# A change to a kernel

A Trainium2 kernel in raw Bass. Each change is traced through the code before it is run; then its result is given, and at the end why.

## The inputs

From the reference program:

~~~python
kernel_name = 'mk_xattn_ffn_d2_seqx_r4_99bfd0'
~~~

The reference program's inputs, by name, type and shape:

~~~text
x: float32 [8, 256, 256]
ctx_1024: float32 [8, 256, 256]
L0_xattn_in_proj_w: float32 [768, 256]
L0_xattn_in_proj_b: float32 [768]
L0_xattn_out_w: float32 [256, 256]
L0_xattn_out_b: float32 [256]
L0_ffn_router_w: float32 [16, 256]
L0_ffn_gate_up_w: float32 [16, 256, 512]
L0_ffn_down_w: float32 [16, 256, 256]
L0_ffn_shared_gate_w: float32 [512, 256]
L0_ffn_shared_up_w: float32 [512, 256]
L0_ffn_shared_down_w: float32 [256, 512]
L1_xattn_Wq: float32 [256, 256]
L1_xattn_bq: float32 [256]
L1_xattn_Wk: float32 [256, 256]
L1_xattn_bk: float32 [256]
L1_xattn_Wv: float32 [256, 256]
L1_xattn_bv: float32 [256]
L1_xattn_Wo: float32 [256, 256]
L1_xattn_bo: float32 [256]
L1_ffn_W_router: float32 [256, 8]
L1_ffn_b_router: float32 [8]
L1_ffn_W1: float32 [8, 256, 1024]
L1_ffn_b1: float32 [8, 1024]
L1_ffn_W2: float32 [8, 1024, 256]
L1_ffn_b2: float32 [8, 256]
~~~

## The kernel

This version passes the check below. Parts that the changes do not touch are left out, as marked.

~~~python
from contextlib import ExitStack
import concourse.bass as bass
from concourse import mybir
def xattn_moe_program(nc, a, out):
    F32, BF16, F16 = mybir.dt.float32, mybir.dt.bfloat16, mybir.dt.float16
    U32, I32 = mybir.dt.uint32, mybir.dt.int32
    ALU, ACT, AX = mybir.AluOpType, mybir.ActivationFunctionType, mybir.AxisListType
    ds = bass.ds
    P = 128
    N, D = a["x"].shape
    T = N // P
    KD = D // P
# ... lines 13 to 15 left out
    H, HD = 16, 16
# ... lines 17 to 21 left out
    SHIFT = 32768.0
# ... lines 23 to 30 left out
    SPREAD = [[0, 1, 3, 4, 4], [0, 2, 3, 4, 5, 7, 8]]
# ... lines 32 to 36 left out
    WCOL = [KD * UPW[l] + HK[l] * D for l in range(2)]
# ... lines 38 to 46 left out
    with ctx:
        def sb(name, shape, dt=F32):
            return ctx.enter_context(nc.sbuf_tensor(name, shape, dt))
        def sem(name):
            return ctx.enter_context(nc.semaphore(name))
# ... lines 52 to 54 left out
        xn_d = [dram(f"xn_d{l}", (N, D), F32) for l in range(2)]
        y_d = dram("y_d", (NS[0] * P, D), F32)
        x_res = sb("x_res", [P, T, D])
        consts = sb("consts", list(a["consts"].shape))
        ident, ltri, ones = consts[:, 0:P], consts[:, P:2 * P], consts[:, 2 * P:3 * P]
# ... lines 60 to 63 left out
        k_stack, q_stack = (arena[:, w:w + 8192].bitcast(F16).rearrange("p (h t) -> p h t", h=H // 2) for w in (0, 8192))
# ... lines 65 to 79 left out
        y_got = [arena[:, w:w + 2 * TC * D].rearrange("p (i t d) -> p i t d", i=2, t=TC) for w in (20480, 22528, 33024, 36608)]
        probs = [arena2[:, 1024 * i:1024 * (i + 1)] for i in range(4)]
        sh_hid = [arena2[:, 2048 * u:2048 * (u + 1)].rearrange("p (m t) -> p m t", m=SHB) for u in range(2)]
        v_all = arena3[:, 0:T * H * V1].rearrange("p (t h c) -> p t h c", t=T, h=H)
# ... lines 84 to 86 left out
        bvo = sb("bvo", [P, 2, D])
        att = sb("att", [P, D])
        attT = sb("attT", [P, KD, P])
        router_w = sb("router_w", [P, KD, 16])
        router_b = sb("router_b", [P, 16])
        turned_in = [arena4[:, 512:768], arena4[:, 768:1024], att[:], attT[:].rearrange("p k t -> p (k t)")]
# ... lines 93 to 109 left out
        sh_down = xnT_buf[:, 0:1024].rearrange("p (k n) -> p k n", k=SHB)
        place = lambda l, q: arena[:, q * PCOL[l]:(q + 1) * PCOL[l]]
        FIRST0 = 2
        ORDER = [[(q - FIRST0) % PIECES for q in range(PIECES)], [11, 0, 1, 2, 3, 10, 12, 6, 8, 15, 9, 13, 7, 14, 4, 5]]
        staged0 = [arena4[:, 1536 * ((q + 2) % 3):1536 * ((q + 2) % 3 + 1)] for q in range(PIECES)]
        raw_a, raw_b = arena4[:, 0:2048], arena4[:, 2048:4096]
        att_w = sb("att_w", [P, 4, KD, D])
        wv, wo = att_w[:, 2], att_w[:, 3]
        STAGE1 = "a b x a p8 p9 w p15 b x p14 a t w x b".split()
        LANDED1 = "a b x a t w w ahead b x ahead a t w x b".split()
        stages1 = {"a": raw_a, "b": raw_b, "x": xn_buf[:], "t": xnT_buf[:], "w": att_w[:].rearrange("p w k d -> p (w k d)")}
        staged1 = [place(1, int(e[1:])) if e[0] == "p" else stages1[e] for e in STAGE1]
        staged = [staged0, staged1]
        EARLY1 = 4
        up_home = sb("up_home", [P, 2, KD, D])
        sh_homes = [[att_w[:, 0], att_w[:, 1]], [up_home[:, 0], up_home[:, 1]]]
        sh_parts = [[home.bitcast(F16) for home in of] for of in sh_homes]
        SPLIT = [4, 5, 6, 7, 8, 10, 12]
        BY_DVE = [q for q in range(PIECES) if q not in SPLIT]
        wqk = [arena4[:, 2048:3072].rearrange("p (w k d) -> p w k d", w=2, k=KD), up_home[:]]
        bqk_raw, bqk = sb("bqk_raw", [P, 2, KD]), sb("bqk", [P, 2, KD])
        far = arena4[0:16, 3072:3584].bitcast(F16)
        stats = sb("stats", [P, TC, 6])
        mean_var = sb("mean_var", [P, TC, 2])
        var_eps, std, rstd = (sb(n, [P, TC]) for n in ("var_eps", "std", "rstd"))
        neg_max = [sb(f"neg_max{u}", [P, H]) for u in range(2)]
        neg_maxT = sb("neg_maxT", [H, P], F16)
        att_raw = arena[:, 20480:20992]
        inv_den = sb("inv_den", [P, H, 1])
        logits = sb("logits", [P, T, 16])
        top = sb("top", [P, T, 8])
        top_i = sb("top_i", [P, T, 8], U32)
        idx_f = sb("idx_f", [P, 2, T, 1])
        scratch = [arena[:, 16896:19456], arena[:, 14336:16384]]
        hots = [[scratch[l][:, T * NE[l] * i:T * NE[l] * (i + 1)] for i in range(6)] for l in range(2)]
        over2 = [scratch[l][:, T * NE[l] * 6:(T * 6 + 16) * NE[l]].rearrange("p (e c) -> p e c", c=16) for l in range(2)]
        tiles_e, end0, end1, base = (sb(n, [P, 16]) for n in ("tiles_e", "end0", "end1", "base"))
        slot_f = sb("slot_f", [P, 2, T])
        slot = sb("slot", [P, 2, T], I32)
        le2 = [scratch[l][:, (T * 6 + 16) * NE[l]:(T * 6 + 16 + NS[l]) * NE[l]].rearrange("p (s e) -> p s e", e=NE[l]) for l in range(2)]
        exp_f = sb("exp_f", [P, 48])
        expert = sb("expert", [P, 48], I32)
        packed_f = sb("packed_f", [P, 48])
        packed = sb("packed", [P, 48], I32)
        gates = sb("gates", [P, T, 2])
        gap = sb("gap", [P, T])
        iota_b, pcol = sb("iota_b", [P, P], F16), sb("pcol", [P, 1])
        minus = sb("minus", [P, P], F16)
        inv_val = sb("inv_val", [P, 2 * T, 2], F16)
        gate_two = sb("gate_two", [P, 2 * T, 2], F16)
        tile_col = sb("tile_col", [P, 2, 2 * T], I32)
        pad = [sb(f"pad{l}", [P, 48]) for l in range(2)]
        at_f = sb("at_f", [P, 48])
        get_i, put_i = sb("get_i", [P, 48], I32), sb("put_i", [P, 48], I32)
        slot_gate = sb("slot_gate", [P, 48])
        bank = ctx.enter_context(nc.psum_tensor("bank", [P, 8, 512], F32))
        trT = bank[:, 0:2]
# ... lines 167 to 173 stand in the diff
        posP, cntP = bank[:, 4], bank[:, 5]
        invP, gateP = cntP, posP
        sgP, suP = [bank[:, 0], bank[:, 1]], [bank[:, 2], bank[:, 3]]
        sdP = bank[:, 6:8]
        lowP = [bank[:, 0:2], bank[:, 2:4]]
        upP = [bank[:, 2 * u:2 * u + 2] for u in range(2)]
        yP = [bank[:, 4 + u, 0:D] for u in range(2)]
        rowsTP = [bank[:, 6 + u, 0:D] for u in range(2)]
        once = {n: sem(n) for n in ("consts_in", "ones_set", "far_set", "far_in", "w_in", "wqk_in", "wqk_ready", "gates_ready", "cnt_mm", "iota_ready", "bias_step", "sum_in")}
        x_in = [sem(f"x_in{c}") for c in range(min(NC, 2))]
        def block_sems(l):
            names = """var_ready sd_ready xn_ready bo_added k_mm v_mm tr_mm q_mm k_hi xT_ready q_hi
                kparts_ready qparts_ready v_ready chunk_step
                max_mm max_read nmt_mm nm_ready shift_in sc_mm exp_done pv_mm raw_ready ott_mm norm_step
                norm_done at_mm atT_ready op_mm x_att
                r_mm lg_ready xn_kept
                step routed
                w_hi w_lo xt_mm rows_hi rowsT_ready up_mm hid_a hidT_ready dn_mm y_ready x_ffn""".split()
            s = {n: sem(f"{n}_{l}") for n in names}
            s["k_in"], s["q_in"] = ([sem(f"{n}_in{u}_{l}") for u in range(2)] for n in "kq")
            s["ctx_in"] = [sem(f"ctx_in{u}_{l}") for u in range(1 if l else 2)]
            if l == 0:
                s["hid_v"] = sem("hid_v_0")
            else:
                s["y_step"] = sem("y_step_1")
                s["half_mm"], s["half_low"] = sem("half_mm_1"), sem("half_low_1")
            s["w_staged"] = {u: sem(f"w_staged_{u}_{l}") for u in ("a b x t w ahead".split() if l else range(3))}
            for n in ("rows_in",) + (("b1_in", "b2_in") if l else ("gathered",)):
                s[n] = [sem(f"{n}{u}_{l}") for u in range(2)]
            s["y_stored"] = [sem(f"y_stored{u}_{l}") for u in range(RESULTS[l])]
            return s
        B = [block_sems(l) for l in range(2)]
        sh = {n: sem(f"sh_{n}") for n in ("w_in", "gu_mm", "act", "hid", "d_mm", "x", "p_hi", "p_lo")}
        class Steps:
            def __init__(self, eng, s, start=0):
                self.eng, self.sem, self.start, self.n = eng, s, start, 0
            def then(self, ins):
                self.n += 1
                ins.then_inc(self.sem, 1)
                self.eng.wait_ge(self.sem, self.start + self.n)
        def low_done(eng, q):
            if q in SPLIT:
                eng.wait_ge(B[1]["half_low"], 2 * (SPLIT.index(q) + 1))
            else:
                eng.wait_ge(B[1]["w_lo"], BY_DVE.index(q) + 1)
        def after(eng, s, count):
            if not (isinstance(count, int) and count <= 0):
                eng.wait_ge(s, count)
        def in_pairs(eng, n, step):
            step(0, 0)
            step(1, 1)
            with eng.Fori(1, n // 2) as j:
                for u in range(2):
                    step(j * 2 + u, u)
        def in_chunks(step):
            for c in range(NC):
# ... lines 230 to 246 left out
        def least(x, top):
            return min(x, top) if isinstance(x, int) else x
# ... lines 249 to 264 left out
        def place_shift(queue, l, i):
            s = B[l]
            queue.wait_ge(s["nm_ready"], i + 1)
            for g in range(2):
                queue.dma_start(q_stack[64 * g + KR:64 * g + KR + 1, :, ds(i * P, P)],
                                neg_maxT[8 * g:8 * g + 8]).then_inc(s["shift_in"], 16)
# ... lines 271 to 277 left out
        def load_attention_weights(queue, l):
# ... lines 279 to 285 left out
            for i in range(2):
                queue.dma_start(bvo[:, i], a[f"bvo{l}"][i:i + 1, :].to_broadcast([P, D])).then_inc(once["w_in"], 16)
# ... lines 288 to 295 left out
        def _(sp):
# ... lines 297 to 380 left out
            def load_biases():
                s, S = B[1], NS[1]
                sp.wait_ge(s["routed"], 3)
                def step(i, u):
# ... lines 385 to 388 left out
                    sp.dma_start(b2_row[u], a["exp_b2"][ds(e, 1)].to_broadcast([P, D])).then_inc(s["b2_in"][u], 16)
# ... lines 390 to 425 left out
        def _(pe):
            mm, tr = nc.tensor.matmul, nc.tensor.transpose
            def keep_running(to, n, cols):
                for _ in range(n):
                    mm(to[:, 0:cols], ident, consts[:, 0:cols], start=True, stop=True)
            def project(l):
# ... lines 432 to 434 left out
                def keys(c):
# ... lines 436 to 440 left out
                    for m in range(KD):
                        for k in range(KD):
                            last = mm(kP[:, m], wk[:, k, m * P:(m + 1) * P], ctxT[:, k, c * CW:(c + 1) * CW], start=k == 0, stop=k == KD - 1)
                    last.then_inc(s["k_mm"], 1)
                def turn_tokens(c, u):
                    if l == 0 and c == NC - 1:
                        pe.wait_ge(s["xT_ready"], c)
                        keep_running(trT[:, 0], 3, 3 * P)
                    pe.wait_ge(s["xn_ready"], c + 1)
                    after(pe, s["xT_ready"], c)
                    for t in range(TC):
                        for k in range(KD):
                            last = tr(trT[:, k, t * P:(t + 1) * P], xn[u][:, t, k * P:(k + 1) * P], ident)
                    last.then_inc(s["tr_mm"], 1)
                def values(c):
                    after(pe, s["v_ready"], c)
                    for t in range(TC):
                        for k in range(KD):
                            last = mm(vP[:, t // 2, (t % 2) * D:(t % 2 + 1) * D], ctxT[:, k, c * CW + t * P:c * CW + (t + 1) * P], wv[:, k],
                                      start=k == 0, stop=k == KD - 1)
                    last.then_inc(s["v_mm"], 1)
                def queries(c, u):
# ... lines 463 to 466 left out
                    for m in range(KD):
                        for k in range(KD):
                            last = mm(qP[:, m], wq[:, k, m * P:(m + 1) * P], xnT[u][:, k], start=k == 0, stop=k == KD - 1)
                    last.then_inc(s["q_mm"], 1)
                def output_bias():
                    pe.wait_ge(once["w_in"], (l + 1) * W_IN)
                    for k in range(KD):
                        last = tr(bank[:, 7, k * P:(k + 1) * P], bvo[:, 0, k * P:(k + 1) * P], ident)
                    last.then_inc(once["bias_step"], 1)
                    pe.wait_ge(once["bias_step"], l * 5 + 2)
                    for k in range(KD):
                        last = mm(bank[:, 6, 0:D], att[:, k * P:(k + 1) * P], wo[:, k], start=k == 0, stop=k == KD - 1)
                    last.then_inc(once["bias_step"], 1)
                if l == 0:
                    pe.wait_ge(once["consts_in"], 16)
                    mm(bank[:, 6, 0:P], ones, ltri, start=True, stop=True)
                    mm(bank[:, 7, 0:1], ltri, ones[:, 0:1], start=True, stop=True).then_inc(once["cnt_mm"], 1)
# ... lines 484 to 514 left out
                    queries(1, 1)
                    turn_tokens(2, 0)
                    queries(2, 0)
                    turn_tokens(3, 1)
                    first_maxima(l, 0, 2)
                    queries(NC - 1, 1)
                    first_maxima(l, 2, 8)
                    turn_first(l)
            def first_maxima(l, lo, hi):
                s, KW = B[l], KV[l]
                HM = H // (4 * KW)
                if lo == 0:
                    pe.wait_ge(s["xT_ready"], NC)
                    stacked(pe, s["k_in"], 0)
                    stacked(pe, s["q_in"], 0)
                for m in range(lo, hi):
                    if l and m >= 2:
                        if m == 2:
                            pe.wait_ge(s["v_ready"], NC)
                        keep_running(spare, 5 if m == 2 else 1, 3 * P if m == 2 else 2 * P)
                    after(pe, s["max_read"], m - 1)
                    for hh in range(HM):
                        h = m * HM + hh
                        last = mm(mx[m % 2][:, hh * KW * P:(hh + 1) * KW * P], q_stack[group_rows(h, KR), at(h), 0:P],
                                  k_stack[group_rows(h, KR), at(h), 0:KW * P], start=True, stop=True)
                    last.then_inc(s["max_mm"], 1)
            def turn_first(l):
                s = B[l]
                if l:
                    keep_running(spare, 2, P)
                pe.wait_ge(s["max_read"], 4 * KV[l])
                tr(mx[0][0:H, 0:P], neg_max[0][:], ident).then_inc(s["nmt_mm"], 1)
            def attend(l):
                s = B[l]
                KW = KV[l]
                NM = 4 * KW
                HM = H // NM
                NP = 2 * KW
                keys = lambda i: i * P if KW == 1 else (i // 2) * (2 * P)
                def maxima(i, lo, hi):
                    if lo == 0:
                        stacked(pe, s["k_in"], i // TC)
                        stacked(pe, s["q_in"], i // TC)
                    for m in range(lo, hi):
                        if isinstance(i, int) and i == 1:
                            if l == 0 and m == 0:
                                pe.wait_ge(s["v_ready"], NC)
                            if l == 0 and m == 2:
                                keep_running(spare, 5, 3 * P)
                            elif m:
                                keep_running(spare, 1, 2 * P)
                        after(pe, s["max_read"], i * NM + m - 1)
                        for hh in range(HM):
                            h = m * HM + hh
                            last = mm(mx[m % 2][:, hh * KW * P:(hh + 1) * KW * P], q_stack[group_rows(h, KR), at(h), ds(i * P, P)],
                                      k_stack[group_rows(h, KR), at(h), ds(keys(i), KW * P)], start=True, stop=True)
# ... lines 571 to 577 stand in the diff
                    if p == 0:
                        if i == 0:
                            pe.wait_ge(once["far_in"], (l + 1) * 2 * 16)
                        pe.wait_ge(s["shift_in"], (i + 1) * 2 * 16)
                    after(pe, s["exp_done"], i * NP + p - 1)
                    for hh in (0, 4, 1, 5, 2, 6, 3, 7):
                        h = half * 8 + hh
                        last = mm(sc[p % 2][:, hh // 4, (hh % 4) * P:(hh % 4 + 1) * P], k_stack[group_rows(h, KR + 1), at(h), ds(keys(i) + kv * P, P)],
                                  q_stack[group_rows(h, KR + 1), at(h), ds(i * P, P)], start=True, stop=True)
                    last.then_inc(s["sc_mm"], 1)
                def values(i, u, half):
                    if half == 0:
                        after(pe, s["raw_ready"], i)
                    pe.wait_ge(s["exp_done"], i * NP + (half + 1) * KW)
                    for hh in range(8):
                        h = half * 8 + hh
                        j, g = h % 4, h // 4
                        for kv in range(KW):
                            pr = probs[2 * u + half] if KW == 1 else probs[half * KW + kv]
                            last = mm(attP[32 * j:32 * j + V1, g * P:(g + 1) * P], v_all[:, i // KW * KW + kv, h], pr[:, hh * P:(hh + 1) * P],
                                      start=kv == 0, stop=kv == KW - 1)
                    last.then_inc(s["pv_mm"], 1)
                def turn_back(i):
                    pe.wait_ge(s["raw_ready"], i + 1)
                    after(pe, s["x_att"], i)
                    pe.wait_ge(s["nm_ready"], least(i + 3, T))
                    for g in range(4):
                        last = tr(misc[:, g * P:(g + 1) * P], att_raw[:, g * P:(g + 1) * P], ident)
                    last.then_inc(s["ott_mm"], 1)
                def turn_attention(i):
                    pe.wait_ge(s["norm_done"], i + 1)
                    for k in range(KD):
                        last = tr(misc[:, k * P:(k + 1) * P], att[:, k * P:(k + 1) * P], ident)
                    last.then_inc(s["at_mm"], 1)
# ... lines 612 to 618 stand in the diff
                    if left > 0:
                        turn_maxima(i + 1, 1 - u)
                    for p in range(NP):
                        scores(i, p)
                        if left > 1:
                            maxima(i + 2, SPREAD[l][p], SPREAD[l][p + 1])
                        if first:
                            keep_running(attP, 1, 2 * P)
                        if p == 0 and isinstance(i, int) and 13 <= i < 13 + (1 if l else FIRST0):
                            keep_running(spare, 2, 2 * P)
                        if p == 0 and not first:
                            turn_back(i - 1)
                        if p == max(NP - 2, 1) and not first:
                            turn_attention(i - 1)
                    values(i, u, 0)
                    if left > 1:
                        maxima(i + 2, SPREAD[l][NP], SPREAD[l][NP + 1])
                    if not first:
                        project_out(i - 1)
                    if left > 1:
                        maxima(i + 2, SPREAD[l][NP + 1], NM)
                    values(i, u, 1)
                pe.wait_ge(s["nm_ready"], 1)
                maxima(1, 0, NM)
                pe.wait_ge(s["kparts_ready"], NC)
                pe.wait_ge(s["v_ready"], NC)
                pe.wait_ge(s["qparts_ready"], NC)
                pe.wait_ge(once["bias_step"], (l + 1) * 5)
                for i in range(T):
                    step(i, i % 2)
                turn_back(T - 1)
                turn_normal(l, 0)
                turn_attention(T - 1)
                project_out(T - 1)
            def turn_normal(l, c):
                s = B[l]
                pe.wait_ge(s["xn_ready"], NC + c + 1)
                pe.wait_ge(s["xT_ready"], NC + c)
                for t in range(TC):
                    for k in range(KD):
                        last = tr(trR[:, k, t * P:(t + 1) * P], xn_all[l][c][:, t, k * P:(k + 1) * P], ident)
                last.then_inc(s["tr_mm"], 1)
            def route(l):
                s, E = B[l], NE[l]
                def score(c, u):
                    if l:
                        keep_running(bank[:, 2], 2, 2 * P)
                    pe.wait_ge(s["xT_ready"], NC + c + 1)
                    after(pe, s["lg_ready"], c - 1)
                    if c == 1:
                        pe.wait_ge(s["x_att"], T)
                    for t in range(TC):
                        for k in range(KD):
                            turned = (xnT if l else xnf)[u][:, k, t * P:(t + 1) * P]
                            last = mm(rP[u][:, t * E:(t + 1) * E], turned, router_w[:, k, 0:E], start=k == 0, stop=k == KD - 1)
                    last.then_inc(s["r_mm"], 1)
                for c in range(NC):
                    score(c, c % 2)
                    if c + 1 < NC:
                        turn_normal(l, c + 1)
                    if l == 0:
                        shared_up(0, c)
            def dispatch(l):
                s, E = B[l], NE[l]
                hot = hots[l][2]
                pe.wait_ge(s["routed"], 2)
                mm(posP[:, 0:T * E], ltri, hot[:, 0:T * E], start=True, stop=True)
                mm(cntP[:, 0:T * E], ones, hot[:, 0:T * E], start=True, stop=True).then_inc(once["cnt_mm"], 1)
            def take_high(q, half):
# ... lines 688 to 691 left out
                for b in range(2):
                    cols = slice((2 * half + b) * 512, (2 * half + b + 1) * 512)
                    mm(lowP[half][:, b], ident, staged1[q][:, cols], start=True, stop=False)
                    last = mm(lowP[half][:, b], minus[:], high[:, cols], start=False, stop=True)
                last.then_inc(s["half_mm"], 1)
            def invert(l):
# ... lines 698 to 705 left out
                for i in range(2 * T):
                    last = mm(invP[:, 0:2 * S], inv_col[l][:, i], inv_two[l][:, i].rearrange("p v s -> p (v s)"), start=i == 0, stop=i == 2 * T - 1)
                last.then_inc(once["cnt_mm"], 1)
                if l:
# ... lines 710 to 713 left out
                    for i in range(2 * T):
                        last = mm(gateP[:, 0:2 * S], inv_col[l][:, i], inv_two[l][:, i].rearrange("p v s -> p (v s)"), start=i == 0, stop=i == 2 * T - 1)
# ... lines 716 to 718 left out
            def shared_up(c, m):
# ... lines 720 to 722 left out
                for w, to in ((0, sgP), (1, suP)):
                    for n, (part, x) in enumerate(PASSES):
                        for k in range(KD):
                            last = mm(to[m % 2], sh_parts[w][part][:, k, m * P:(m + 1) * P], xs[c][x][:, k],
                                      start=n == 0 and k == 0, stop=n == len(PASSES) - 1 and k == KD - 1)
                    last.then_inc(sh["gu_mm"], 1)
            def shared_down(c, u):
# ... lines 730 to 734 left out
                for t in range(TC):
                    for k in range(SHB):
                        last = mm(sdP[:, t // 2, (t % 2) * D:(t % 2 + 1) * D], sh_hid[u][:, k, t * P:(t + 1) * P], sh_down[:, k],
                                  start=k == 0, stop=k == SHB - 1)
                last.then_inc(sh["d_mm"], 1)
            def experts(l):
# ... lines 741 to 762 left out
                def find_second(e, k):
                    for part in range(2):
                        pe.lower_ap(wts_bytes[:, ds(e + place_of(1, part, k * D), 2 * D)].bitcast(F16))
# ... lines 766 to 784 left out
                def turn_rows(i, u):
                    for k in range(KD):
                        last = tr(rowsTP[u][:, k * P:(k + 1) * P], rows[l][u][:, k * P:(k + 1) * P], ident)
# ... lines 788 to 795 left out
                def first_product(e, u, n):
                    m, (w, x), k = n // (len(PASSES) * KD), PASSES[n // KD % len(PASSES)], n % KD
                    last = mm(upP[u][:, m // (UB // 2), m % (UB // 2) * P:(m % (UB // 2) + 1) * P],
# ... lines 799 to 805 left out
                def second_product(e, u, n):
                    k, (w, x) = n // len(PASSES), PASSES[n % len(PASSES)]
                    last = mm(yP[u], hidT[u][x][:, k], weights(e, 1, w, k * D, D), start=n == 0, stop=n == n_second - 1)
                    if n == n_second - 1:
                        last.then_inc(s["dn_mm"], 1)
                def step(i, w):
                    left, u = S - 1 - i if isinstance(i, int) else S, 1 - w % 2
                    first = isinstance(i, int) and i == 0
                    if w == 0:
                        loaded[:] = experts_of(0, QUAD + 1) if first else experts_of(i - 1, min(QUAD, left) + 2)
                    e = loaded[w - 1 if isinstance(i, int) and i < QUAD else w] if not first else None
                    e_next = loaded[w + 1 if isinstance(i, int) and i < QUAD else w + 2] if left > 0 else None
                    if left > 0:
                        may_multiply(i + 1)
                    if left > 1:
# ... lines 821 to 827 left out
                    for n in range(n_second):
                        second_product(e, u, n)
                        if left > 0:
# ... lines 831 to 838 left out
                if l:
                    low_done(pe, PIECES - 2)
                    keep_running(bank[:, 4], 3, 3 * P)
# ... lines 842 to 879 left out
        def _(act):
# ... lines 881 to 887 left out
            def project(l):
# ... lines 889 to 916 left out
                def output_bias():
                    act.wait_ge(once["bias_step"], l * 5 + 1)
                    fn(att[:], bank[:, 7, 0:D], ACT.Copy).then_inc(once["bias_step"], 1)
# ... lines 920 to 961 left out
            def attend(l):
# ... lines 963 to 965 left out
                def step(i, u):
# ... lines 967 to 986 left out
                    fn(att_raw, attP, ACT.Copy).then_inc(s["raw_ready"], 1)
                def copy_attention(i):
                    act.wait_ge(s["at_mm"], i + 1)
                    after(act, s["op_mm"], i)
                    fn(attT[:].rearrange("p k t -> p (k t)"), misc[:, 0:D], ACT.Copy).then_inc(s["atT_ready"], 1)
# ... lines 992 to 1093 left out
            def experts0():
# ... lines 1095 to 1102 left out
                def gate(i, u):
                    act.wait_ge(s["up_mm"], 2 * i + 1)
                    after(act, s["hid_v"], i - 1)
                    fn(gate_act[u], upP[u][:, 0, 0:D], ACT.Silu, scale=1 / WS).then_inc(s["hid_a"], 1)
# ... lines 1107 to 1140 left out
        def _(dve):
# ... lines 1142 to 1144 left out
            def normalise(l, c, u, chain, n, free):
# ... lines 1146 to 1151 left out
                v.tensor_scalar(var_eps[:], mean_var[:, :, 1], EPS, None, ALU.add).then_inc(B[l]["var_ready"], 1)
# ... lines 1153 to 1155 left out
                for t in range(TC):
                    last = v.tensor_scalar(xn[u][:, t], x_res[:, ds(c * TC + t, 1)].rearrange("p o d -> p (o d)"),
                                           mean_var[:, t, 0:1], rstd[:, t:t + 1], ALU.subtract, ALU.mult)
                last.then_inc(B[l]["xn_ready"], 1)
            def project(l):
                s = B[l]
                def cut_rest(parts, f, bias, s_ready):
                    for m in range(KD):
                        last = v.scalar_tensor_tensor(out=parts[:, 1, m], in0=f[:, m], scalar=bias[:, m:m + 1], in1=parts[:, 0, m],
                                                      op0=ALU.add, op1=ALU.subtract)
# ... lines 1166 to 1182 left out
                def output_bias():
                    dve.wait_ge(once["bias_step"], l * 5 + 3)
                    v.tensor_tensor(bvo[:, 1], bank[:, 6, 0:D], bvo[:, 1], ALU.add).then_inc(once["bias_step"], 1)
                if l == 0:
                    prepare(0, 0)
                    keys(0)
                    output_bias()
                    for c in range(NC - 1):
                        if c:
                            keys(c)
                        prepare(c + 1, 1 - c % 2)
                        queries(c)
                        if c == NC - 3:
                            shared_low(0)
                            shared_low(1)
                    first_maxima(l, 0, 2)
                    keys(NC - 1)
                    first_maxima(l, 2, 4)
                    keep_first(l)
                else:
                    keys(0)
                    output_bias()
                    prepare(0, 0, lambda: keys(1))
                    prepare(1, 1, lambda: keys(2))
                    prepare(2, 0, lambda: queries(0))
                    keys(3)
                    prepare(3, 1, lambda: queries(1))
                    queries(2)
                    first_maxima(l, 0, 2)
                queries(NC - 1)
                dve.wait_ge(s["qparts_ready"], NC)
                v.memset(attP, 0.0).then_inc(once["bias_step"], 1)
                if l:
                    first_maxima(l, 2, 8)
                    keep_first(l)
            def first_maxima(l, lo, hi):
                s, KW = B[l], KV[l]
                HM = H // (4 * KW)
                for m in range(lo, hi):
                    dve.wait_ge(s["max_mm"], m + 1)
                    v.tensor_reduce(neg_max[0][:, column(m * HM):column(m * HM) + 2 * HM - 1:2], mx[m % 2].rearrange("p (h k) -> p h k", h=HM),
                                    AX.X, ALU.max, negate=True).then_inc(s["max_read"], 1)
            def keep_first(l):
                dve.wait_ge(B[l]["nmt_mm"], 1)
                v.tensor_scalar(neg_maxT[:], mx[0][0:H, 0:P], 1 / SHIFT, None, ALU.mult).then_inc(B[l]["nm_ready"], 1)
            def attend(l):
                s = B[l]
                KW = KV[l]
                NM = 4 * KW
                HM = H // NM
                def maxima(i, u, lo, hi):
                    after(dve, s["nmt_mm"], i - 1)
                    for m in range(lo, hi):
                        dve.wait_ge(s["max_mm"], i * NM + m + 1)
                        v.tensor_reduce(neg_max[u][:, column(m * HM):column(m * HM) + 2 * HM - 1:2], mx[m % 2].rearrange("p (h k) -> p h k", h=HM),
                                        AX.X, ALU.max, negate=True).then_inc(s["max_read"], 1)
                def keep_maxima(i):
                    dve.wait_ge(s["nmt_mm"], i + 1)
                    after(dve, s["shift_in"], i * 2 * 16)
                    v.tensor_scalar(neg_maxT[:], misc[0:H, 0:P], 1 / SHIFT, None, ALU.mult).then_inc(s["nm_ready"], 1)
                def divide(i):
                    dve.wait_ge(s["ott_mm"], i + 1)
                    sums = misc.rearrange("p (h c) -> p h c", c=32)
                    v.reciprocal(inv_den[:], sums[:, :, HD:V1]).then_inc(s["norm_step"], 1)
                    dve.wait_ge(s["norm_step"], i + 1)
                    after(dve, s["at_mm"], i)
                    v.tensor_tensor(att[:].rearrange("p (h d) -> p h d", h=H), sums[:, :, 0:HD],
                                    inv_den[:].to_broadcast([P, H, HD]), ALU.mult).then_inc(s["norm_done"], 1)
# ... lines 1251 to 1257 stand in the diff
                    if left > 0:
                        keep_maxima(i + 1)
                    if left > 1:
                        maxima(i + 2, u, 0, SPREAD[l][1])
                    if not first:
                        divide(i - 1)
                    if left > 1:
                        maxima(i + 2, u, SPREAD[l][1], SPREAD[l][2 * KW + 1])
                    if isinstance(i, int) and i == 1:
                        dve.wait_ge(s["bo_added"], NC)
                    if not first:
                        add(i - 1)
                    if left > 1:
                        maxima(i + 2, u, SPREAD[l][2 * KW + 1], NM)
                    if isinstance(i, int) and i < 2:
                        return
                    if left > 1:
                        measure(early_stats[:, ds(i - 2, 1)].rearrange("p o n -> p (o n)"), i - 2)
                    else:
                        measure(stats[:, 1 - left], i - 2)
                    if isinstance(i, int) and 12 <= i < 12 + (1 if l else FIRST0):
                        cut_low(l, i - 12)
                    if left == 1:
                        chain.n = EARLY + 1
                        dve.wait_ge(chain.sem, chain.start + chain.n)
                        for t in range(EARLY):
                            last = v.bn_aggr(early_mean_var[:, t], early_stats[:, t])
                        chain.then(last)
                        v.tensor_scalar(early_var, early_mean_var[:, :, 1], EPS, None, ALU.add).then_inc(s["var_ready"], 1)
                    if left == 0:
                        chain.n += 1
                        dve.wait_ge(s["sd_ready"], NC + 1)
                        chain.then(v.reciprocal(early_rstd, early_std))
                        if l:
                            dve.wait_ge(s["sc_mm"], T * 2 * KW)
                        for c in range(NC - 1):
                            apply(c, early_mean_var[:, c * TC:(c + 1) * TC], early_rstd[:, c * TC:(c + 1) * TC])
                            if c == 0:
                                divide(T - 1)
                def measure(to, i):
                    dve.wait_ge(s["x_att"], i + 1)
                    v.bn_stats(to, x_res[:, ds(i, 1)].rearrange("p o d -> p (o d)")).then_inc(chain.sem, 1)
                def apply(c, of, r):
                    for t in range(TC):
                        last = v.tensor_scalar(xn_all[l][c][:, t], x_res[:, c * TC + t], of[:, t, 0:1], r[:, t:t + 1], ALU.subtract, ALU.mult)
                    last.then_inc(s["xn_ready"], 1)
                maxima(1, 1, 0, NM)
                in_all_pairs(dve, T, step, 2)
                add(T - 1)
                measure(stats[:, 2], T - 2)
                measure(stats[:, 3], T - 1)
                chain.n += 2
                dve.wait_ge(chain.sem, chain.start + chain.n)
                for t in range(TC):
                    last = v.bn_aggr(mean_var[:, t], stats[:, t])
                chain.then(last)
                v.tensor_scalar(var_eps[:], mean_var[:, :, 1], EPS, None, ALU.add).then_inc(s["var_ready"], 1)
                dve.wait_ge(s["sd_ready"], NC + 2)
                chain.then(v.reciprocal(rstd[:], std[:]))
                apply(NC - 1, mean_var, rstd)
            def route(l):
                s, E = B[l], NE[l]
                chain = routing[l]
                def step(c, u):
# ... lines 1322 to 1329 left out
                    v.tensor_tensor(logits[:, ds(c * TC, TC), 0:E], rP[u][:, 0:TC * E].rearrange("p (t e) -> p t e", t=TC),
                                    router_b[:, 0:E].rearrange("p (o e) -> p o e", o=1).to_broadcast([P, TC, E]),
                                    ALU.add).then_inc(s["lg_ready"], 1)
# ... lines 1333 to 1340 left out
            def dispatch(l):
# ... lines 1342 to 1360 left out
                v.tensor_tensor(ha, h1, h2, ALU.add).then_inc(s["routed"], 1)
# ... lines 1362 to 1370 left out
                for d in STEPS(T):
                    v.tensor_copy(dst[:, 0:d], src[:, 0:d])
                    chain.then(v.tensor_tensor(dst[:, d:T], src[:, d:T], src[:, 0:T - d], ALU.add))
# ... lines 1374 to 1381 left out
                for d in STEPS(E):
                    v.tensor_copy(dst[:, 0:d], src[:, 0:d])
                    chain.then(v.tensor_tensor(dst[:, d:E], src[:, d:E], src[:, 0:E - d], ALU.add))
# ... lines 1385 to 1394 left out
                for k in range(1, QUAD + 2):
                    chain.then(v.scalar_tensor_tensor(out=packed_f[:, 0:S - k], in0=exp_f[:, k:S], scalar=float(E ** k),
                                                      in1=packed_f[:, 0:S - k], op0=ALU.mult, op1=ALU.add))
# ... lines 1398 to 1405 left out
                chain.then(v.tensor_scalar(base[:, 0:E], base[:, 0:E], float(P), None, ALU.mult))
                chain.then(v.tensor_tensor(other, run, cn, ALU.subtract))
                chain.then(v.tensor_tensor(other, other, over_t(base[:, 0:E]), ALU.add))
                chain.then(v.tensor_tensor(other, posP[:, 0:T * E].rearrange("p (t e) -> p t e", t=T), other, ALU.add))
                for i, h in enumerate((h1, h2)):
                    chain.then(v.tensor_tensor(cn, h, other, ALU.mult))
                    chain.then(v.reduce_sum(slot_f[:, i], cn, axis=AX.X))
                v.tensor_copy(slot[:], slot_f[:]).then_inc(s["routed"], 1)
                if l == 1:
# ... lines 1415 to 1418 left out
                    chain.then(v.tensor_scalar(slot_f[:, 0], gap[:], 1.0, None, ALU.add))
                    chain.then(v.reciprocal(gates[:, :, 0], slot_f[:, 0]))
                    chain.then(v.tensor_tensor(gates[:, :, 1], gates[:, :, 0], gap[:], ALU.mult))
# ... lines 1422 to 1429 left out
            def inverse_values(l, values):
                n, S = 2 * T, NS[l]
                return v.tensor_tensor(inv_two[l], inv_one[l].rearrange("p i (o s) -> p i o s", o=1).to_broadcast([P, n, 2, S]),
                                       values[:].rearrange("p i (v o) -> p i v o", o=1).to_broadcast([P, n, 2, S]), ALU.mult)
# ... lines 1434 to 1460 left out
            def inverse_read(l):
# ... lines 1462 to 1464 left out
                v.tensor_scalar(pad[0][:, 0:S], tile_of, 0.0, pcol[:], ALU.is_equal, ALU.mult)
                if l:
                    v.tensor_scalar(pad[1][:, 0:S], tile_of, 0.0, float(N), ALU.is_equal, ALU.mult)
                chain.then(v.tensor_scalar(at_f[:, 0:S], tile_of, float(P), None, ALU.mult))
                chain.then(v.tensor_tensor(at_f[:, 0:S], at_f[:, 0:S], p_of, ALU.add))
                chain.then(v.tensor_tensor(put_i[:, 0:S], at_f[:, 0:S], pad[0][:, 0:S], ALU.add))
                last = v.tensor_scalar(get_i[:, 0:S], put_i[:, 0:S], N - 1, None, ALU.bitwise_and)
                if l:
                    chain.then(last)
                    last = v.tensor_tensor(put_i[:, 0:S], get_i[:, 0:S], pad[1][:, 0:S], ALU.add)
                last.then_inc(s["routed"], 1)
            def shared_low(w):
                dve.wait_ge(sh["p_hi"], w + 1)
                v.scalar_tensor_tensor(out=sh_parts[w][1], in0=(sh_gate, sh_up)[w], scalar=WS, in1=sh_parts[w][0],
                                       op0=ALU.mult, op1=ALU.subtract).then_inc(sh["p_lo"], 1)
# ... lines 1480 to 1482 left out
            def shared_hidden(c, m):
# ... lines 1484 to 1487 left out
                v.tensor_tensor(sh_hid[c % 2][:, m], suP[m % 2], sh_act[:, (m % 2) * 512:(m % 2 + 1) * 512], ALU.mult).then_inc(sh["hid"], 1)
            def shared_add(c):
                dve.wait_ge(sh["d_mm"], c + 1)
                x = x_res[:, ds(c * TC, TC)].rearrange("p (b t) d -> p b (t d)", b=2)
                v.scalar_tensor_tensor(out=x, in0=sdP, scalar=1 / WS, in1=x, op0=ALU.mult, op1=ALU.add).then_inc(sh["x"], 1)
            def cut_low(l, q):
# ... lines 1494 to 1496 left out
                v.scalar_tensor_tensor(out=low, in0=staged[l][q], scalar=WS, in1=high, op0=ALU.mult, op1=ALU.subtract).then_inc(s["w_lo"], 1)
# ... lines 1498 to 1507 left out
            def keep_result(l, i, w):
# ... lines 1509 to 1511 left out
                if l == 0:
                    v.tensor_scalar(y_rows[w], yP[u], 1 / (WS * HS[0]), None, ALU.mult).then_inc(s["y_ready"], 1)
                else:
                    dve.wait_ge(s["b2_in"][u], (i // 2 + 1) * 16)
                    v.scalar_tensor_tensor(out=y_rows[u], in0=yP[u], scalar=1 / (WS * HS[1]), in1=b2_row[u],
                                           op0=ALU.mult, op1=ALU.add).then_inc(s["y_step"], 1)
                    dve.wait_ge(s["y_step"], i + 1)
                    v.tensor_scalar(y_rows[u], y_rows[u], slot_gate[:, ds(i, 1)], None, ALU.mult).then_inc(s["y_ready"], 1)
            def experts(l):
                s, S = B[l], NS[l]
                def hidden0(i, u):
# ... lines 1523 to 1525 left out
                    v.scalar_tensor_tensor(out=hid[:, 0:D], in0=upP[u][:, 1, 0:D], scalar=HS[0] / WS, in1=gate_act[u],
                                           op0=ALU.mult, op1=ALU.mult).then_inc(s["hid_v"], 1)
                    dve.wait_ge(s["hid_v"], i + 1)
                    after(dve, s["dn_mm"], i - 1)
                    hidden_parts(0, hid[:, 0:D], [hidT[u][part][:, 0:KD].rearrange("p k t -> p (k t)") for part in range(2)], i)
# ... lines 1531 to 1555 left out
            def combine(l, g):
# ... lines 1557 to 1560 left out
                for i in range(2):
                    for t in range(g * T // GROUPS, (g + 1) * T // GROUPS):
                        last = v.scalar_tensor_tensor(out=x_res[:, t], in0=y_got[g][:, i, t - g * TC], scalar=gates[:, t, i:i + 1],
                                                      in1=x_res[:, t], op0=ALU.mult, op1=ALU.add)
# ... lines 1565 to 1570 left out
            v.tensor_scalar(minus[:], ident, -1 / WS, None, ALU.mult)
            dve.wait_ge(once["cnt_mm"], 1)
            v.tensor_copy(iota_b[:], bank[:, 6, 0:P]).then_inc(once["iota_ready"], 1)
            v.tensor_copy(pcol[:], bank[:, 7, 0:1]).then_inc(once["iota_ready"], 1)
# ... lines 1575 to 1604 left out
        def _(pool):
# ... lines 1606 to 1615 left out
            pool.memset(far, SHIFT).then_inc(once["far_set"], 1)
            for l in range(2):
# ... lines 1618 to 1624 left out
                def add_bias(c, u):
                    pool.wait_ge(s["xn_ready"], c + 1)
                    x = x_res[:, ds(c * TC, TC)]
                    pool.tensor_tensor(x, x, bvo[:, 1:2].to_broadcast([P, TC, D]), ALU.add).then_inc(s["bo_added"], 1)
                in_pairs(pool, NC, add_bias)
                def keep_sum(c):
                    pool.wait_ge(s["x_att"], (c + 1) * TC)
# ... lines 1632 to 1640 left out
                S = NS[l]
# ... lines 1642 to 1651 left out
                def put(i):
                    pool.wait_ge(s["y_ready"], i + 1)
                    after(pool, s["y_stored"][1 - i % 2], (i + 1) // 2 * 16)
                    pool.indirect_dma_start(out, bass.IndirectOffsetOnAxis(ap=put_i[:, i:i + 1], axis=0),
                                            y_rows[i % 2], None, bounds_check=N - 1, oob_is_err=False, compute_op=ALU.add).then_inc(s["y_stored"][i % 2], 16)
# ... lines 1657 to 1665 left out
                if l == 0:
                    pool.wait_ge(s["dn_mm"], S)
                    pool.memset(far, SHIFT).then_inc(once["far_set"], 1)
# ... lines 1669 to 1708 left out
~~~

## The check

Each version is built for the chip and then run in the instruction-level simulator with its race detector on. The run must end, and the outputs must be finite and agree with the reference within bounds. A version can fail by a data race, a semaphore race, a deadlock, NaN or inf, wrong values, a read of memory that it has not written, or a refusal by the build. The simulator fills memory that was never written with NaN and refuses most reads of bytes that still belong to an earlier tile.

## Change 1, to the kernel above

~~~diff
--- before.py
+++ after.py
@@ -167,7 +167,7 @@
         kP, vP, qP = bank[:, 2:4], bank[:, 4:6], bank[:, 6:8]
         mx = [bank[:, 0], bank[:, 1]]
         sc = [bank[:, 2:4], bank[:, 4:6]]
-        attP, misc = bank[:, 6], bank[:, 7]
+        attP, misc, projP = bank[:, 6], bank[:, 7], bank[:, 7, D:2 * D]
         spare = bank[:, 4]
         rP = [bank[:, 6], bank[:, 7]]
         trR = bank[:, 4:6]
@@ -571,7 +571,6 @@
                         last.then_inc(s["max_mm"], 1)
                 def turn_maxima(i, u):
                     pe.wait_ge(s["max_read"], (i + 1) * NM)
-                    after(pe, s["x_att"], i - 2)
                     tr(misc[0:H, 0:P], neg_max[u][:], ident).then_inc(s["nmt_mm"], 1)
                 def scores(i, p):
                     half, kv = p // KW, p % KW
@@ -612,7 +611,7 @@
                 def project_out(i):
                     pe.wait_ge(s["atT_ready"], i + 1)
                     for k in range(KD):
-                        last = mm(misc[:, 0:D], attT[:, k], wo[:, k], start=k == 0, stop=k == KD - 1)
+                        last = mm(projP, attT[:, k], wo[:, k], start=k == 0, stop=k == KD - 1)
                     last.then_inc(s["op_mm"], 1)
                 def step(i, u):
                     first, left = isinstance(i, int) and i == 0, T - 1 - i if isinstance(i, int) else T
@@ -1251,7 +1250,7 @@
                 def add(i):
                     dve.wait_ge(s["op_mm"], i + 1)
                     x = x_res[:, ds(i, 1)].rearrange("p o d -> p (o d)")
-                    v.tensor_tensor(x, misc[:, 0:D], x, ALU.add).then_inc(s["x_att"], 1)
+                    v.tensor_tensor(x, projP, x, ALU.add).then_inc(s["x_att"], 1)
                 chain = routing[l]
                 def step(i, u):
                     first, left = isinstance(i, int) and i == 0, T - 1 - i if isinstance(i, int) else T
~~~

### Trace

1. Hunks in order.
 - `projP = bank[:, 7, D:2 * D]` is added beside `misc = bank[:, 7]`, in the same 2 KiB bank.
 - `turn_maxima` loses `after(pe, s["x_att"], i - 2)` and still writes `misc[0:H, 0:P]`.
 - `project_out` writes `projP` instead of `misc[:, 0:D]`, and still increments `op_mm`.
 - `add` (DVE) reads `projP`, and still waits on `op_mm` and increments `x_att`.

2. Shapes. `trT` uses two banks as KD planes and `attT` is [P, KD, P], so KD = 2 and D = 256. `projP` is columns 256 to 511 of bank 7, 1 KiB per partition, ending exactly at the bank's end. The matmul output is fp32, 256 columns, in one bank. DVE reads one PSUM input and one SBUF input. All of this is legal.

3. Who writes `projP` before `add` reads it? `project_out(i)` writes all 256 columns with k=0 start and k=1 stop, then increments `op_mm`; `add(i)` waits `op_mm >= i+1`. The producer and reader were moved together. The last tile is also served, by `project_out(T - 1)` and `add(T - 1)`.

4. Could `turn_back` overwrite unread `projP`? It writes misc columns 0 to 511, but `after(pe, s["x_att"], i)` remains. For turn_back(i-1) it requires x_att >= i-1, so add(i-2) has finished. That closes. `project_out` follows `norm_done` and `atT_ready`, so DVE's division and ACT's attT copy have read the bank.

5. Do the accumulate bits suffer? The transpose in `turn_maxima` comes after both matmuls of the previous projection in PE order, and no group is open across it. A cleared bit leaves data alone, so the sum in `projP` survives.

6. Does anything replace the removed wait? The transpose writes columns 0 to 127 of bank 7 on partitions 0 to 15; `add` reads columns 256 to 511 on all partitions. Bytes are disjoint, bank and first quadrant are shared. The Trainium skill's PSUM page says any two engines on one bank × quadrant at once collide, even at disjoint columns. An order is therefore still needed.

7. Block 1 first. SPREAD[1] ends in 8, so KW = 2 and NM = 8. DVE step i-1 runs add(i-2), then `maxima(i + 2, u, SPREAD[l][2 * KW + 1], NM)`, which for tile i+1 is m = 7. PE's turn_maxima(i+1) waits `max_read >= (i+2)*8`, and this last increment follows the add on DVE's FIFO. Block 1 stays ordered.

8. Block 0. SPREAD[0] = [0, 1, 3, 4, 4], KW = 1, NM = 4, NP = 2. `SPREAD[l][2 * KW + 1]` is SPREAD[0][3] = 4, so the maxima after `add` cover 4 to 4: none. The middle call covers m = 1 to 3 before `add`. So max_read is complete before the add.

9. First trip by hand, l = 0. DVE step 1: keep_maxima(2), maxima(3) m=0, divide(0), maxima(3) m=1..3 bringing max_read to 16, wait `bo_added`, add(0). PE step 1: project_out(0), no more maxima, values(1, 1, 1). PE step 2: turn_maxima(3) waits max_read >= (3+1)*4 = 16 and issues the transpose into bank 7. The old wait here was x_att >= 1, exactly add(0). Now add(0) may be held by `bo_added` or still reading.

10. Middle trip, i = 8: turn_maxima(9) waits max_read >= 40, which DVE reaches in step 7 before add(6). The removed wait asked x_att >= 7. On the last such trip, i = T-2, tile T-1 has the same shape.

11. Could another wait order them? `values(i-1, u, 1)` waits `exp_done >= 2*i`, from ACT; its printed inputs are scores and shifts. The shift for tile i-1 comes from an earlier keep_maxima. turn_back(i-2) in PE step i-1 waits nm_ready >= i+1, which is keep_maxima(i) at the start of DVE step i-1, before add(i-2). `norm_done` is divide(i-2), also before it. ACT's step is partly left out, but no printed wait reaches the add. The eight value matmuls give time between them, not an order.

12. The tail: route's `if c == 1: pe.wait_ge(s["x_att"], T)` still protects rP[1] in bank 7 from add(T-1). That one closes.

13. Forecast: values and semaphore counts hold, and block 1 is ordered through max_read. In block 0 the PE transpose into bank 7 is unordered with DVE's read of the same bank and quadrant, from turn_maxima(3) against add(0) onward. This should be reported as a PSUM bank conflict; the remaining doubt is whether disjoint columns are flagged where timing separates them.

Verdict before the run: it fails with a data race (chance of passing: 27 in 100).

### Result

The version failed with a data race.

~~~text
PsumBankConflict: PSUM bank conflict (core 0): DVE READ(bank) and the earlier PE WRITE(bank) both use PSUM bank 7, partitions 0-31, and nothing orders them: the earlier instruction is PE instruction #254 and engine DVE is only synchronized with PE instructions through #245.
Prior Instruction I-980 :  PE Matmult wait:S[max_read_0]>=16 out=[dt.float32@bank_set+3584:[[4096, 16], [1, 128]]] in=[dt.float32@consts_set:[[464, 128], [1, 128]], dt.float32@neg_max1_set:[[16, 128], [1, 16]]] start_tensor_calc=True stop_tensor_calc=True is_transpose=True tile_size=(128, 32) tile_position=(0, 0)  update:S[nmt_mm_0]++1
Current Instruction I-9989 : DVE TensorTensor wait:S[op_mm_0]>=1 out=[dt.float32@x_res_set:[[4096, 128], [1, 256]]] in=[dt.float32@bank_set+3840:[[4096, 128], [1, 256]], dt.float32@x_res_set:[[4096, 128], [1, 256]]] op=AluOpType.add  update:S[x_att_0]++1
~~~

## Trying a fix

Steps 6, 8 and 9 found this. The prior transpose, waiting only on max_read_0>=16 and writing from column 3584, is turn_maxima(3). The add starting at 3840, waiting on op_mm_0>=1, is add(0). Block 0 needs its final maxima read behind the add, as block 1 has.

~~~diff
--- before.py
+++ after.py
@@ -29,5 +29,5 @@
     NS = [47, 39]
     QUAD = 4
-    SPREAD = [[0, 1, 3, 4, 4], [0, 2, 3, 4, 5, 7, 8]]
+    SPREAD = [[0, 1, 3, 3, 4], [0, 2, 3, 4, 5, 7, 8]]
     GROUPS = NC
     SH = 512
~~~

PE now issues maximum m=3 after project_out(i-1), and DVE reads it after add(i-1). The next turn_maxima waits for that read, so bank 7 is ordered without x_att. All four maxima remain, and project_out does not wait for m=3, so no printed cycle appears. The risk is another use of SPREAD in a left-out line, or a later bank conflict hidden by this one; both look small. Chance of passing: 88 in 100.

The patched version passed the check.

The run confirms that moving the last block 0 maxima behind `add` orders the pair. The patched version was not run on a chip. It cures the fault: `max_read` reaches 16 only after `add(0)`, so the wait on `x_att` stays out and `projP` stays. It gives up issuing m = 3 ahead of `project_out` and reading it ahead of `add` in block 0. That no left-out line uses `SPREAD` otherwise was a guess. Putting the wait on `x_att` back in `turn_maxima` would also order the pair, but it would undo that part of the change.

## Why change 1 failed

The deciding rule is in the Trainium skill's PSUM page: two engines need an order per bank and 32-partition quadrant, even at disjoint columns. Before the change, `after(pe, s["x_att"], i - 2)` in `turn_maxima` gave that order in block 0. The page records an error and wrong read data when two engines overlap so on a chip. Whether these two overlap on silicon is not run.

The trace in hindsight. Steps 8 and 9 decided it, and both hold. Recounted: (3+1)*4 = 16, the old wait 3-2 = 1, 10*4 = 40, and m = 7 after the add in block 1.

Step 11 rested partly on ACT lines left out; the message confirms that nothing orders the pair. Step 13's doubt is settled: disjoint columns are flagged, by bank and partitions 0-31. The trace named no second fault, and the patched version showed none.

To carry over. When a wait between two engines that use one PSUM bank and quadrant is dropped, whichever columns each uses, look for another wait or chain of waits that orders them there. Check it for each block's own schedule constants, since here `max_read` covered block 1 but not block 0.
